# A change to a kernel

A Trainium2 kernel in raw Bass. Each change is traced through the code before it is run; then its result is given, and at the end why.

## The inputs

From the reference program:

~~~python
kernel_name = 'mk_prb_d1_jaxref_r8_455eb1'
~~~

The reference program's inputs, by name, type and shape:

~~~text
L0_attn_hidden_states: float32 [1, 1024, 512]
L0_attn_in_proj_w: float32 [18560, 512]
L0_attn_conv_w: float32 [10240, 1, 4]
L0_attn_conv_b: float32 [10240]
L0_attn_dt_bias: float32 [128]
L0_attn_A_log: float32 [128]
L0_attn_D: float32 [128]
L0_attn_norm_w: float32 [8192]
L0_attn_out_proj_w: float32 [512, 8192]
L0_ffn_c1_w: float32 [16, 512]
L0_ffn_c2_w: float32 [1792, 16]
L0_ffn_w1: float32 [1792, 512]
L0_ffn_w2t: float32 [1792, 512]
~~~

## The kernel

This version passes the check below. Parts that the changes do not touch are left out, as marked.

~~~python
from contextlib import ExitStack
import concourse.bass as bass
from concourse import mybir
F32 = mybir.dt.float32
BF16 = mybir.dt.bfloat16
F32R = mybir.dt.float32r
ALU = mybir.AluOpType
ACT = mybir.ActivationFunctionType
AX = mybir.AxisListType
P = 128
L = 1024
HID = 512
KT = HID // P
NH = 128
HD = 64
DIN = NH * HD
G = 8
N = 128
CW = 4
HG = NH // G
GC = HG * HD
XT = GC // P
WT = XT + 2
HALVES = 2
TH = L // HALVES
CH = TH // P
NT = L // P
EPS = 1e-5
INTER = 1792
BLK = 32
NB = INTER // BLK
RANK = 16
FT = INTER // P
FN = INTER // 4
TABS = 4
CREDIT = 4
TILES = [([0], [1]), ([2], [3]), ([4], []), ([], [5]), ([], [6, 7]), ([8], [9])]
LOADS = [[4, 5], [6, 7], [8], [9], [10, 11], [12, 13]]
AHEAD = 4
SLOTS = CH + 2
TURN_TILES = [([], [])] * (SLOTS - 1) + [([], list(range(WT)))]
TURN_LOADS = [[]] * (SLOTS - 1) + [list(range(AHEAD, WT + AHEAD))]
def bc(ap, axis, shape):
    return ap.unsqueeze(axis).broadcast_to(shape)
def build(nc, hidden, wz, wx, wdt, cw, cb, dt_bias, a_log, d_skip, norm_w, wout, c1, c2, w1, w2, out):
    sets = ExitStack()
    with sets:
        def sb(ctx, name, shape, dt=F32):
            return ctx.enter_context(nc.sbuf_tensor(name, shape, dt))
        def pb(ctx, name, shape, dt=F32):
            return ctx.enter_context(nc.psum_tensor(name, shape, dt))
        def sem(name):
            return sets.enter_context(nc.semaphore(name))
        cs_dram = nc.dram_tensor("cs_scratch", [NT, NH, P], F32, kind="Internal").ap()
        tab_dram = nc.dram_tensor("tab_scratch", [HALVES, G, P, TABS * CH * HG], F32, kind="Internal").ap()
        cst_dram = nc.dram_tensor("csj_scratch", [HALVES, G, P, CH * HG], F32, kind="Internal").ap()
        state_dram = nc.dram_tensor("state_scratch", [G, P, GC], F32, kind="Internal").ap()
        xn_dram = nc.dram_tensor("xn_scratch", [2, P, 2 * TH], F32, kind="Internal").ap()
        rest_dram = nc.dram_tensor("rest_scratch", [P, CH * HID], F32, kind="Internal").ap()
        halo_dram = nc.dram_tensor("halo_scratch", [G, P, WT * (CW - 1)], F32, kind="Internal").ap()
# ... lines 61 to 72 left out
def prologue(nc, sb, sem, banks, xn_dram, xnp, acc, ident, upper, epsc, hidden, wdt, dt_bias, a_log, c1, c2, w1, w2,
             cs_dram, tab_dram, cst_dram, rest_dram, wx, wxs, d_wx):
    TT = G * HG
    with ExitStack() as ctx:
# ... lines 77 to 136 left out
        def residual(t):
            return acc[:, t, :] if t < CH else rest[:, t - CH, :]
        def normed(t):
            return (xnz if t < CH else xn1)[:, :, (t % CH) * P:(t % CH + 1) * P]
        block = ctx.enter_context(nc.Block())
        @block.sync
        def _(sp):
            for t in range(NT):
                sp.dma_start(residual(t), hidden[t * P:(t + 1) * P, :]).then_inc(s_hid[t], 16)
            sp.dma_start(wdts[:], wdt).then_inc(s_w["dt"], 16)
            sp.dma_start(dtb[:], bc(dt_bias, 0, [P, NH])).then_inc(s_w["dt"], 16)
            sp.dma_start(aneg[:], bc(a_log, 0, [P, NH])).then_inc(s_w["dt"], 16)
            sp.dma_start(c1s[:], c1).then_inc(s_w["c"], 16)
            sp.dma_start(c2s[:], c2).then_inc(s_w["c"], 16)
            sp.dma_start(w1s[:], w1).then_inc(s_w["w1"], 16)
            for name, part in (("w2b", slice(7, FT)), ("w2a", slice(0, 7))):
                sp.dma_start(w2s[:, part], w2[:, part]).then_inc(s_w[name], 16)
            for t in range(2):
                sp.dma_start(wxs[:, t], wx[t]).then_inc(d_wx[t], 16)
            sp.wait_ge(s_xnT, NT)
            sp.dma_start(xn_dram.rearrange("a p f -> p a f"), xn1[:].rearrange("p (a k) t -> p a (k t)", a=2)
                         ).then_inc(s_late, 16)
            sp.wait_ge(s_csT, 2)
            sp.dma_start(cs_dram.rearrange("t h p -> h t p"), csT[:]).then_inc(s_spill, 16)
            for half in range(HALVES):
                sp.wait_ge(s_tab, 5 * (half + 1))
                sp.dma_start(tab_dram[half].rearrange("g p f -> p g f"),
                             tabs[:].rearrange("p g a c h -> p g (a c h)")).then_inc(s_spill, 16)
                sp.dma_start(cst_dram[half].rearrange("g p f -> p g f"),
                             csj[:].rearrange("p g c h -> p g (c h)")).then_inc(s_spill, 16)
                sp.wait_ge(s_spill, 16 * (1 + 2 * (half + 1)))
            sp.wait_ge(s_add, NT)
            sp.dma_start(rest_dram, rest[:].rearrange("p c n -> p (c n)")).then_inc(s_spill, 16)
            sp.wait_ge(s_spill, 16 * (2 + 2 * HALVES))
            sp.wait_ge(s_late, 16)
        @block.gpsimd
        def _(pool):
            pool.memset(ident[:], 0.0).then_inc(s_pool, 1)
            pool.memset(upper[:], 1.0).then_inc(s_pool, 1)
            pool.memset(epsc[:], EPS).then_inc(s_const, 1)
            pool.wait_ge(s_pool, 2)
            pool.affine_select(out=ident[:], in_=ident[:], compare_op=ALU.not_equal, fill=1.0, base=0,
                               pattern=[[-1, P]], channel_multiplier=1).then_inc(s_const, 1)
            pool.affine_select(out=upper[:, 0, :], in_=upper[:, 0, :], compare_op=ALU.is_ge, fill=0.0, base=0,
                               pattern=[[1, P]], channel_multiplier=-1).then_inc(s_const, 1)
            pool.iota(ramp[:], pattern=[[-1, BLK]], base=BLK, channel_multiplier=0,
                      allow_small_or_imprecise_dtypes=True).then_inc(s_const, 1)
            pool.wait_ge(s_part, 1)
            pool.tensor_tensor(xnp[:, 1], xnz[:], xnp[:, 0], ALU.subtract).then_inc(s_part, 1)
        @block.scalar
        def _(act):
            act.wait_ge(s_const, 4)
            act.wait_ge(s_bn, 2 * NT)
            act.activation(rstd[:], mv[:, :, 1], ACT.Sqrt, bias=epsc[:, 0:1]).then_inc(s_std, 1)
            for t in range(NT):
                act.wait_ge(s_xt, t + 1)
                act.activation(normed(t),
                               banks[t % 2][:, 0:HID].rearrange("p (k c) -> p k c", k=KT),
                               ACT.Copy).then_inc(s_xnT, 1)
            act.activation(xnp[:, 0], xnz[:], ACT.Copy).then_inc(s_part, 1)
            act.wait_ge(s_w["dt"], 48)
            act.activation(aneg[:], aneg[:], ACT.Exp).then_inc(s_dact, 1)
            act.wait_ge(s_sp, 1)
            act.activation(av[:], av[:], ACT.Exp).then_inc(s_dact, 1)
            act.wait_ge(s_sp, 2)
            act.activation(tot[:], tot[:], ACT.Ln).then_inc(s_dact, 1)
            for half in range(2):
                act.wait_ge(s_r, half + 1)
                act.activation(tT[:, half * 512:(half + 1) * 512], banks[3][0:RANK, half * 512:(half + 1) * 512],
                               ACT.Copy).then_inc(s_rc, 1)
            for half in range(HALVES):
                act.wait_ge(s_csm, NT + half + 1)
                act.activation(csT[:, half * CH:(half + 1) * CH, :],
                               banks[1][:, half * 512:(half + 1) * 512].rearrange("p (t c) -> p t c", t=CH),
                               ACT.Copy).then_inc(s_csT, 1)
            def tables(half):
                c0, c1_ = half * CH, (half + 1) * CH
                act.wait_ge(s_cs, 3 * NT + 1)
                if half:
                    act.wait_ge(s_spill, 16 * (1 + 2 * half))
                for k, src in ((1, cs), (2, av), (3, tot)):
                    act.activation(tabs[:, :, k].rearrange("p g c h -> p c g h"),
                                   src[:, c0:c1_, :].rearrange("p c (g h) -> p c g h", g=G),
                                   ACT.Exp).then_inc(s_tab, 1)
            tables(0)
            for t in range(NT):
                for n, b in enumerate((1, 0)):
                    act.wait_ge(s_ht, 2 * t + n + 1)
                    if t:
                        act.wait_ge(s_o, t)
                    act.activation(hmT[:, 7 * b:7 * b + 7, :],
                                   banks[b][:, 0:7 * P].rearrange("p (f c) -> p f c", f=7),
                                   ACT.Copy).then_inc(s_htc, 1)
                if t == 0:
                    tables(1)
# ... lines 232 to 285 left out
            def tables(half):
                c0, c1_ = half * CH, (half + 1) * CH
                dt_half = dt[:, c0:c1_, :].rearrange("p c (g h) -> p c g h", g=G)
                if half:
                    dve.wait_ge(s_spill, 16 * (1 + 2 * half))
                dve.wait_ge(s_tab, 5 * half + 3)
                for c in range(CH):
                    dve.tensor_copy(tabs[:, :, 0, c, :], dt_half[:, c])
                    dve.tensor_copy(csj[:, :, c, :], cs[:, c0 + c, :].rearrange("p (g h) -> p g h", g=G))
                    last = dve.tensor_tensor(tabs[:, :, 2, c, :], tabs[:, :, 2, c, :], dt_half[:, c], ALU.mult)
                last.then_inc(s_tab, 2)
# ... lines 297 to 334 left out
        def _(pe):
# ... lines 336 to 358 left out
            def inner(t):
                for b in (1, 0):
                    for f in (3, 2) if b else (1, 0):
                        if t and f == 0:
                            pe.wait_ge(s_add, t)
                        for k in range(KT):
                            last = pe.matmul(banks[2 + f // 2][:, (f % 2) * 512:(f % 2) * 512 + FN],
                                             normed(t)[:, k, :], w1s[:, k, f * FN:(f + 1) * FN],
                                             start=k == 0, stop=k == KT - 1)
                    last.then_inc(s_h, 1)
            def gate(t, b):
                for f in (2 * b, 2 * b + 1):
                    last = pe.matmul(banks[b][:, (f % 2) * 512:(f % 2) * 512 + FN], tT[:, t * P:(t + 1) * P],
                                     c2s[:, f * FN:(f + 1) * FN], start=True, stop=True)
                last.then_inc(s_in, 1)
# ... lines 374 to 394 left out
            for t in range(NT):
# ... lines 396 to 403 left out
                for n, b in enumerate((1, 0)):
                    pe.wait_ge(s_htc, 2 * t + n + 1)
                    if t + 1 < NT:
                        gate(t + 1, b)
                    pe.wait_ge(s_w["w2b" if b else "w2a"], 16)
                    for f in range(7 * b, 7 * b + 7):
                        last = pe.matmul(banks[2][:, 0:HID], hmT[:, f, :], w2s[:, f, :],
                                         start=f == 7, stop=f == 6)
                last.then_inc(s_o, 1)
def scan(nc, sb, sem, banks, wxs, d_wx, xn_dram, xnp, acc, ident, upper, epsc, wz, wx, cw, cb, d_skip, norm_w, wout,
         cs_dram, tab_dram, cst_dram, rest_dram, state_dram, halo_dram, out):
    with ExitStack() as ctx:
        xT = [sb(ctx, f"xT{p}", [P, WT, TH]) for p in range(2)]
        wxp = sb(ctx, "wxp", [P, 2, 2, KT, P], F32R)
        stage = sb(ctx, "stage", [P, GC])
        wzp = sb(ctx, "wzp", [P, 2, KT, GC], F32R)
        wos = sb(ctx, "wos", [P, XT, HID])
        nws = sb(ctx, "nws", [P, XT])
        raw = sb(ctx, "raw", [P, 2, CW - 1 + TH])
        conv = sb(ctx, "conv", [P, 2, TH])
        cws = sb(ctx, "cws", [P, 2, WT, CW])
        cbs = sb(ctx, "cbs", [P, 2, WT])
        halo = sb(ctx, "halo", [P, 2, WT, CW - 1])
# ... lines 427 to 429 left out
        M = [sb(ctx, f"M{b}", [P, HG, P]) for b in range(2)]
# ... lines 431 to 444 left out
        d_cw = [sem(f"d_cw{p}") for p in range(2)]
        d_halo_in = [sem(f"d_halo_in{p}") for p in range(2)]
# ... lines 447 to 450 left out
        wz_hi, wz_lo = sem("wz_hi"), sem("wz_lo")
        w_hi, w_lo = sem("w_hi"), sem("w_lo")
        d_out, d_acc_in = sem("d_out"), sem("d_acc_in")
        tile_mm, tile_raw, tile_tap, tile_conv, tile_silu = (
            sem(x) for x in ("tile_mm", "tile_raw", "tile_tap", "tile_conv", "tile_silu"))
        conv_step = sem("conv_step")
        g_mm, z_mm, xt_mm, yd_mm, st_mm, yo_mm, yt_mm, o_mm = (
            sem(x) for x in ("g_mm", "z_mm", "xt_mm", "yd_mm", "st_mm", "yo_mm", "yt_mm", "o_mm"))
        z_gate, x_tok, m_exp, y_sq, y_rn, yT_cp, rn_step = (
            sem(x) for x in ("z_gate", "x_tok", "m_exp", "y_sq", "y_rn", "yT_cp", "rn_step"))
        m_sub, x_dec, x_d, y_sum = (sem(x) for x in ("m_sub", "x_dec", "x_d", "y_sum"))
        m_hi, m_min, m_lo, x_hi, x_lo = (sem(x) for x in ("m_hi", "m_min", "m_lo", "x_hi", "x_lo"))
        g_cp, x_dt, m_mul, st_dec, st_up, y_off, y_dg, y_gate, o_acc = (
            sem(x) for x in ("g_cp", "x_dt", "m_mul", "st_dec", "st_up", "y_off", "y_dg", "y_gate", "o_acc"))
        st_zero, wo_norm, halo_zero = sem("st_zero"), sem("wo_norm"), sem("halo_zero")
        passed = sem("passed")
        tileb = banks[0]
        zb, xb, yb = banks[1], banks[2], banks[3]
        def done(count, k):
            return count + (k + 1 + CREDIT)
        def splits(half, i, p, t):
            return t + 2 < WT or half < HALVES - 1 or not isinstance(i, int)
        def plan(half, nhalf):
            return (TURN_TILES, TURN_LOADS) if (half, nhalf) == (0, 1) else (TILES, LOADS)
        def units(eng, body, first_tiles):
            if first_tiles:
                for t in range(WT):
                    first_tiles(t)
            for half in range(HALVES):
                with eng.Fori(0, G // 2 - 1) as i:
                    for p in range(2):
                        body(half, i, p, half)
                for p in range(2):
                    body(half, G // 2 - 1, p, half if p == 0 else half + 1)
        def counts(eng, half, i, p):
            pair = i + half * (G // 2)
            if not isinstance(pair, int):
                pair = eng.snap(pair)
            u = pair * 2 + p
            return pair, u, pair * (2 * CH) + p * CH, pair * (2 * WT) + (p + 1) * WT
        block = ctx.enter_context(nc.Block())
        def group_of_next(half, i, p):
            g = i * 2 + p + 1
            return g % G if isinstance(g, int) else g
        @block.sync
        def _(sp):
            sp.sem_inc(d_state_out, 16)
            def load_tile(w0, par, g, t):
                w = par * WT + t
                row = g * WT + t
                if isinstance(row, int):
                    row %= G * WT
                sp.wait_ge(w_lo, done(w0, t - 2))
                sp.dma_start(wxs[:, w % 2], wx[row]).then_inc(d_wx[w % 2], 16)
            def load_conv(g, par, nhalf, w0):
                sp.wait_ge(tile_conv, done(w0, -1))
                sp.dma_start(cws[:, par], cw[g]).then_inc(d_cw[par], 16)
                sp.dma_start(cbs[:, par], cb[g]).then_inc(d_cw[par], 16)
                if nhalf == 1:
                    sp.dma_start(halo[:, par].rearrange("p t c -> p (t c)"), halo_dram[g]).then_inc(d_halo_in[par], 16)
            def load_tab(g, par, half):
                sp.dma_start(tab[:, par].rearrange("p a c h -> p (a c h)"), tab_dram[half, g]).then_inc(d_tab[par], 16)
                sp.dma_start(csj[:, par].rearrange("p c h -> p (c h)"), cst_dram[half, g]).then_inc(d_tab[par], 16)
                sp.dma_start(dsk[:, par], bc(d_skip[g], 0, [P, HG])).then_inc(d_tab[par], 16)
            def load_cs(q0, half, g, c):
                sp.wait_ge(m_lo, done(q0, c - 2))
                sp.wait_ge(m_hi, done(q0, c - 2))
                sp.dma_start(M[c % 2][:],
                             cs_dram[half * CH + c, bass.ds(g * HG, HG), :].unsqueeze(0).broadcast_to([P, HG, P])
                             ).then_inc(d_cs[c % 2], 16)
            def load_gate(n, g, k):
                if k or not isinstance(n, int):
                    sp.wait_ge(wz_lo, n + k)
                sp.dma_start(stage[:], wz[g, :, k]).then_inc(d_wz, 16)
            def leave(half, q0, c):
                t = half * CH + c
                sp.wait_ge(o_acc, done(q0, c))
                sp.dma_start(out[t * P:(t + 1) * P, :], acc[:, c, :]).then_inc(d_out, 16)
                if half == 0:
                    sp.wait_ge(d_out, 16 * (c + 1))
                    sp.dma_start(acc[:, c, :], rest_dram[:, c * HID:(c + 1) * HID]).then_inc(d_acc_in, 16)
# ... lines 532 to 540 left out
            def body(half, i, p, nhalf):
# ... lines 542 to 546 left out
                for s in range(SLOTS):
# ... lines 548 to 554 left out
                            sp.wait_ge(st_up, done(q0, -1))
                            sp.dma_start(state[:, 0], state_dram[g]).then_inc(d_state_in, 16)
                    if s == 0 and half == 0:
                        sp.wait_ge(tile_tap, done(w0, -1))
                        sp.dma_start(halo_dram[g], halo[:, p].rearrange("p t c -> p (t c)")).then_inc(d_halo_out, 16)
                    if s == 1:
                        after = half * G + (g if isinstance(g, int) else 0) + 2
# ... lines 562 to 605 left out
        def _(pe):
            for s in (tile_mm, g_mm, z_mm, xt_mm, yd_mm, st_mm, yo_mm, yt_mm, o_mm):
                pe.sem_inc(s, CREDIT)
            def project(w0, par, t):
                w = par * WT + t
                pe.wait_ge(w_lo, done(w0, t))
                pe.wait_ge(tile_raw, done(w0, t - 2))
                for k in range(KT):
                    for a, b in ((0, 0), (0, 1), (1, 0)):
                        last = pe.matmul(tileb[:, (w % 2) * 512:(w % 2) * 512 + TH], wxp[:, w % 2, a, k, :],
                                         xnp[:, b, k, :], start=k == 0 and a + b == 0, stop=k == KT - 1 and a == 1)
                last.then_inc(tile_mm, 1)
            def body(half, i, p, nhalf):
                _, u, q0, w0 = counts(pe, half, i, p)
                def project_next(ts):
                    if nhalf == 1 and half == 0 and ts:
                        pe.wait_ge(xn_lo, 2)
                    if nhalf < HALVES:
                        for t in ts:
                            project(w0, 1 - p, t)
                tiles, loads = plan(half, nhalf)
                for s in range(SLOTS):
                    if s < CH:
                        tok = slice(s * P, (s + 1) * P)
                        if s == 0:
                            pe.wait_ge(tile_silu, done(w0, 1 - WT))
                        pe.wait_ge(y_dg, done(q0, max(s - 2, -1)))
                        pe.wait_ge(g_cp, done(q0, s - 1))
# ... lines 634 to 700 left out
                    if s < CH:
                        if s:
                            pe.wait_ge(st_up, done(q0, s - 1))
                        else:
                            pe.wait_ge(yT_cp, done(q0, -1))
                            pe.wait_ge(tile_silu, done(w0, -1))
                        for k in range(XT):
                            last = pe.transpose(xb[:, k * P:(k + 1) * P], xT[p][:, 2 + k, tok], ident[:])
# ... lines 709 to 723 left out
            units(pe, body, lambda t: project(0, 0, t))
        @block.scalar
        def _(act):
            for s in (tile_raw, tile_silu, z_gate, x_tok, m_exp, y_sq, y_rn, yT_cp, m_hi, w_hi):
                act.sem_inc(s, CREDIT)
            act.wait_ge(halo_zero, 1)
            def copy_raw(w0, par, t):
                w = par * WT + t
                act.wait_ge(tile_mm, done(w0, t))
                act.wait_ge(tile_conv, done(w0, t - 2))
                act.wait_ge(tile_tap, done(w0, t - 2))
                act.activation(raw[:, w % 2, CW - 1:], tileb[:, (w % 2) * 512:(w % 2) * 512 + TH],
                               ACT.Copy).then_inc(tile_raw, 1)
            def split(pair, w0, par, t):
                w = par * WT + t
                act.wait_ge(d_wx[w % 2], (pair * WT + (w // 2 + 1)) * 16)
                act.wait_ge(tile_mm, done(w0, t - 2))
                act.activation(wxp[:, w % 2, 0], wxs[:, w % 2], ACT.Copy).then_inc(w_hi, 1)
            def silu_tile(w0, q0, par, t):
                w = par * WT + t
                act.wait_ge(tile_conv, done(w0, t))
                if q0 is not None:
                    act.wait_ge(yo_mm, done(q0, -1))
                act.activation(xT[par][:, t, :], conv[:, w % 2, :], ACT.Silu).then_inc(tile_silu, 1)
            def split_gate(n, z0, k):
                act.wait_ge(d_wz, (n + (k + 1)) * 16)
                if k == 0 and z0 is not None:
                    act.wait_ge(z_mm, done(z0, CH - 1))
                act.activation(wzp[:, 0, k], stage[:], ACT.Copy).then_inc(wz_hi, 1)
            def decay(q0, c):
                act.wait_ge(m_min, done(q0, c))
                act.activation(M[c % 2][:], M[c % 2][:], ACT.Exp).then_inc(m_exp, 1)
            def first(t):
                if t == 0:
                    split(0, 0, 0, 0)
                    split(0, 0, 0, 1)
                copy_raw(0, 0, t)
                split(0, 0, 0, t + 2)
                if t:
                    silu_tile(0, None, 0, t - 1)
                if t >= WT - KT:
                    split_gate(0, None, t - (WT - KT))
                if t == WT - 1:
                    silu_tile(0, None, 0, t)
                    decay(0, 0)
            def body(half, i, p, nhalf):
# ... lines 770 to 774 left out
                for s in range(SLOTS):
                    if more and s <= CH:
                        for t in tiles[s][0]:
                            copy_raw(w0, 1 - p, t)
                            if splits(half, i, p, t):
                                split(npair, w0, 1 - p, t + 2)
                    if s >= 2:
                        c = s - 2
                        act.wait_ge(yt_mm, done(q0, c))
                        act.wait_ge(o_mm, done(q0, c - 1))
                        act.activation(yT[:].rearrange("p k c -> p (k c)"), xb[:], ACT.Copy).then_inc(yT_cp, 1)
                    if more and s > CH:
                        split_gate((u + 1) * KT, q0, 2)
                    if more and s > CH:
                        for t in tiles[s][0]:
                            copy_raw(w0, 1 - p, t)
                            if splits(half, i, p, t):
                                split(npair, w0, 1 - p, t + 2)
                    if more and s >= CH:
                        if turn and s == CH:
                            act.wait_ge(z_mm, done(q0, CH - 1))
                            for n in range(2):
                                act.wait_ge(d_stage, 16 * (n + 1))
                                act.activation(xnp[:, 0, 2 * n:2 * n + 2].rearrange("p k t -> p (k t)"), stage[:],
                                               ACT.Copy).then_inc(xn_hi, 1)
                        if s == CH:
                            split_gate((u + 1) * KT, q0, 0)
                    if s < CH:
                        act.wait_ge(m_mul, done(q0, s))
                        act.wait_ge(yd_mm, done(q0, s - 1))
                        act.activation(Mp[:, 0], M[s % 2][:], ACT.Copy).then_inc(m_hi, 1)
                    if s >= 2:
                        c = s - 2
                        act.wait_ge(y_gate, done(q0, c))
                        act.wait_ge(o_acc, done(q0, c - 4))
                        act.wait_ge(x_lo, done(q0, min(s - 1, CH - 1)))
                        act.activation(xdt[:], y[:], ACT.Square, accum_out=ssq[:, c:c + 1]).then_inc(y_sq, 1)
                        act.wait_ge(y_sq, done(q0, c))
                        act.activation(rn[:, c:c + 1], ssq[:, c:c + 1], ACT.Ln, scale=1.0 / GC,
                                       bias=epsc[:, 0:1]).then_inc(rn_step, 1)
                        act.wait_ge(rn_step, q0 + (c + 1))
                        act.activation(rn[:, c:c + 1], rn[:, c:c + 1], ACT.Exp, scale=-0.5).then_inc(y_rn, 1)
                    if more and s > CH:
                        split_gate((u + 1) * KT, q0, 3)
# ... lines 819 to 825 left out
                    if s < CH:
                        act.wait_ge(xt_mm, done(q0, s))
                        act.wait_ge(y_dg, done(q0, s - 2))
                        act.wait_ge(y_sum, done(q0, s - 2))
                        act.activation(xtok[:, s % 2], xb[:], ACT.Copy).then_inc(x_tok, 1)
                    if more and s == CH:
                        split_gate((u + 1) * KT, q0, 1)
                    if more:
                        for t in tiles[s][1]:
                            copy_raw(w0, 1 - p, t)
                            if splits(half, i, p, t):
                                split(npair, w0, 1 - p, t + 2)
                            if turn and t:
# ... lines 839 to 844 left out
                    if s < CH:
                        act.wait_ge(z_mm, done(q0, s))
                        act.wait_ge(y_gate, done(q0, s - 1))
                        act.activation(gates[:], zb[:], ACT.Silu).then_inc(z_gate, 1)
            units(act, body, first)
        @block.gpsimd
        def _(pool):
            for s in (w_lo, tile_tap, m_sub, x_dec, x_d, y_sum):
                pool.sem_inc(s, CREDIT)
            pool.memset(raw[:], 0.0).then_inc(halo_zero, 1)
            pool.wait_ge(halo_zero, 1)
            def ready(eng):
                eng.sem_inc(passed, 1)
            def tap(pair, w0, par, half, t):
                w = par * WT + t
                if t == 0:
                    pool.wait_ge(d_cw[par], (pair + 1) * 32)
                    if half == 1:
                        pool.wait_ge(d_halo_in[par], (pair + (1 - G // 2)) * 16)
                pool.wait_ge(tile_raw, done(w0, t))
                pool.wait_ge(tile_silu, done(w0, t - 2))
                ready(pool)
                if half == 0:
                    pool.tensor_copy(halo[:, par, t, :], raw[:, w % 2, TH:])
                else:
                    pool.tensor_copy(raw[:, w % 2, 0:CW - 1], halo[:, par, t, :])
                pool.tensor_scalar(conv[:, w % 2], raw[:, w % 2, CW - 1:], cws[:, par, t, CW - 1:CW],
                                   cbs[:, par, t:t + 1], ALU.mult, ALU.add).then_inc(tile_tap, 1)
            def split(w0, par, t):
                w = par * WT + t
                pool.wait_ge(w_hi, done(w0, t))
                pool.tensor_tensor(wxp[:, w % 2, 1], wxs[:, w % 2], wxp[:, w % 2, 0], ALU.subtract).then_inc(w_lo, 1)
            def subtract(u, q0, par, c):
                pool.wait_ge(d_cs[c % 2], (u * (CH // 2) + (c // 2 + 1)) * 16)
                pool.tensor_tensor(M[c % 2][:], M[c % 2][:], bc(csj[:, par, c], 2, [P, HG, P]),
                                   ALU.subtract).then_inc(m_sub, 1)
            def first(t):
                if t == 0:
                    split(0, 0, 0)
                    split(0, 0, 1)
                tap(0, 0, 0, 0, t)
                split(0, 0, t + 2)
                if t == WT - 1:
                    pool.wait_ge(d_tab[0], 48)
                    subtract(0, 0, 0, 0)
            def body(half, i, p, nhalf):
# ... lines 891 to 894 left out
                for s in range(SLOTS):
                    if more:
                        for t in tiles[s][0]:
                            tap(npair, w0, 1 - p, nhalf, t)
                            if splits(half, i, p, t):
                                split(w0, 1 - p, t + 2)
                    if s < CH - 1:
                        subtract(u, q0, p, s + 1)
                    elif s == CH and more:
                        pool.wait_ge(d_tab[1 - p], (npair + 1) * 48)
                        subtract(u + 1, q0 + CH, 1 - p, 0)
                    if 1 <= s <= CH:
                        c = s - 1
                        pool.wait_ge(y_off, done(q0, c))
                        pool.wait_ge(y_dg, done(q0, c))
                        pool.tensor_tensor(y[:], y[:], xtok[:, c % 2], ALU.add).then_inc(y_sum, 1)
                    if more:
                        for t in tiles[s][1]:
                            tap(npair, w0, 1 - p, nhalf, t)
                            if splits(half, i, p, t):
                                split(w0, 1 - p, t + 2)
                    if s < CH:
                        pool.wait_ge(x_tok, done(q0, s))
                        pool.wait_ge(st_mm, done(q0, s - 1))
                        pool.tensor_tensor(xdec[:].rearrange("p (h d) -> p h d", h=HG),
                                           xtok[:, s % 2].rearrange("p (h d) -> p h d", h=HG),
                                           bc(tab[:, p, 2, s], 2, [P, HG, HD]), ALU.mult).then_inc(x_dec, 1)
                        pool.wait_ge(x_dt, done(q0, s))
                        pool.wait_ge(x_dec, done(q0, s))
                        pool.tensor_tensor(xtok[:, s % 2].rearrange("p (h d) -> p h d", h=HG),
                                           xtok[:, s % 2].rearrange("p (h d) -> p h d", h=HG),
                                           bc(dsk[:, p], 2, [P, HG, HD]), ALU.mult).then_inc(x_d, 1)
                    if s == 0 and half == 0:
                        pool.wait_ge(st_up, done(q0, -1))
                        pool.wait_ge(d_state_out, (u + 1) * 16)
                        ready(pool)
                        pool.memset(state[:, 0], 0.0).then_inc(st_zero, 1)
                    if s == 1:
                        pool.wait_ge(d_wo, (u + 1) * 32)
                        ready(pool)
                        for k in range(XT):
                            last = pool.tensor_scalar(wos[:, k, :], wos[:, k, :], nws[:, k:k + 1], 1.0,
                                                      ALU.mult, ALU.mult)
                        last.then_inc(wo_norm, 1)
            units(pool, body, first)
        @block.vector
        def _(dve):
            for s in (tile_conv, g_cp, x_dt, m_mul, st_up, y_off, y_dg, y_gate, o_acc,
                      m_min, m_lo, x_hi, x_lo):
                dve.sem_inc(s, CREDIT)
            def convolve(w0, par, t):
                w = par * WT + t
                dve.wait_ge(tile_tap, done(w0, t))
                for k in range(CW - 1):
                    if k:
                        dve.wait_ge(conv_step, w0 * 2 + (2 * t + k))
                    last = dve.scalar_tensor_tensor(out=conv[:, w % 2], in0=raw[:, w % 2, k:k + TH],
                                                    scalar=cws[:, par, t, k:k + 1], in1=conv[:, w % 2],
                                                    op0=ALU.mult, op1=ALU.add)
                    last.then_inc(conv_step if k < CW - 2 else tile_conv, 1)
            def split_gate(n, k):
                dve.wait_ge(wz_hi, n + (k + 1))
                dve.tensor_tensor(wzp[:, 1, k], stage[:], wzp[:, 0, k], ALU.subtract).then_inc(wz_lo, 1)
            def bound(q0, c):
                dve.wait_ge(m_sub, done(q0, c))
                dve.tensor_scalar(M[c % 2][:], M[c % 2][:], 0.0, None, ALU.min).then_inc(m_min, 1)
            def take_state(q0, half, p, c):
                dve.wait_ge(st_mm, done(q0, c))
                dve.wait_ge(st_dec, q0 + (c + 1))
                if half == HALVES - 1 and c == CH - 1:
                    dve.sem_inc(st_up, 1)
                else:
                    dve.tensor_tensor(state[:, (c + 1) % 2], xb[:], state[:, (c + 1) % 2],
                                      ALU.add).then_inc(st_up, 1)
                dve.wait_ge(yo_mm, done(q0, c))
                dve.wait_ge(yt_mm, done(q0, c - 1))
                dve.wait_ge(y_sq, done(q0, c - 1))
                dve.tensor_tensor(y[:].rearrange("p (h d) -> p h d", h=HG),
                                  zb[:].rearrange("p (h d) -> p h d", h=HG),
                                  bc(tab[:, p, 1, c], 2, [P, HG, HD]), ALU.mult).then_inc(y_off, 1)
            def add_out(q0, half, c):
                if half == 1:
                    dve.wait_ge(d_acc_in, 16 * (c + 1))
                dve.wait_ge(o_mm, done(q0, c))
                dve.wait_ge(y_rn, done(q0, c))
                dve.wait_ge(o_acc, done(q0, c - 1))
                dve.scalar_tensor_tensor(out=acc[:, c, :], in0=zb[:, 0:HID], scalar=rn[:, c:c + 1],
                                         in1=acc[:, c, :], op0=ALU.mult, op1=ALU.add).then_inc(o_acc, 1)
            def first(t):
                convolve(0, 0, t)
                if t >= WT - KT:
                    split_gate(0, t - (WT - KT))
                if t == WT - 1:
                    bound(0, 0)
            def body(half, i, p, nhalf):
# ... lines 990 to 993 left out
                for s in range(SLOTS):
                    if s < CH:
                        if s == 0:
                            dve.wait_ge(d_tab[p], (pair + 1) * 48)
                        dve.wait_ge(g_mm, done(q0, s))
                        dve.wait_ge(st_mm, done(q0, s - 2))
                        dve.tensor_tensor(gb[:, s % 2].rearrange("p a c -> p (a c)"), yb[:, 0:2 * P],
                                          upper[:].rearrange("p a c -> p (a c)"), ALU.mult).then_inc(g_cp, 1)
                    if s < CH:
                        dve.wait_ge(m_exp, done(q0, s))
                        dve.wait_ge(g_cp, done(q0, s))
                        dve.tensor_tensor(M[s % 2][:], M[s % 2][:], bc(gb[:, s % 2, 0, :], 1, [P, HG, P]),
                                          ALU.mult).then_inc(m_mul, 1)
                    if 1 <= s <= CH:
                        c = s - 1
                        if c == 0 and half == 0:
                            dve.wait_ge(st_zero, u + 1)
                        if c == 0 and half == 1:
                            dve.wait_ge(d_state_in, (u + (1 - G)) * 16)
# ... lines 1013 to 1016 left out
                        else:
                            dve.tensor_tensor(state[:, (c + 1) % 2].rearrange("p (h d) -> p h d", h=HG),
                                              state[:, c % 2].rearrange("p (h d) -> p h d", h=HG),
                                              bc(tab[:, p, 3, c], 2, [P, HG, HD]), ALU.mult).then_inc(st_dec, 1)
                    if more and s > CH:
                        split_gate((u + 1) * KT, 2)
                    if more and s != 1:
                        for t in tiles[s][0]:
                            convolve(w0, 1 - p, t)
                    if 1 <= s <= CH:
                        c = s - 1
                        dve.wait_ge(yd_mm, done(q0, c))
                        dve.wait_ge(x_d, done(q0, c))
                        dve.tensor_tensor(xtok[:, c % 2], yb[:], xtok[:, c % 2], ALU.add).then_inc(y_dg, 1)
                    if s == 1:
                        take_state(q0, half, p, 0)
                    if more and s == 1:
                        for t in tiles[s][0]:
                            convolve(w0, 1 - p, t)
                    if s < CH:
                        dve.wait_ge(m_hi, done(q0, s))
                        dve.tensor_tensor(Mp[:, 1], M[s % 2][:], Mp[:, 0], ALU.subtract).then_inc(m_lo, 1)
                    if s < CH - 1:
# ... lines 1040 to 1056 left out
                    if s < CH:
                        dve.wait_ge(x_tok, done(q0, s))
                        dve.wait_ge(x_lo, done(q0, s - 1))
                        dve.wait_ge(y_sq, done(q0, max(s - 2, -1)))
                        dve.tensor_tensor(xdt[:].rearrange("p (h d) -> p h d", h=HG),
                                          xtok[:, s % 2].rearrange("p (h d) -> p h d", h=HG),
                                          bc(tab[:, p, 0, s], 2, [P, HG, HD]), ALU.mult).then_inc(x_dt, 1)
                        dve.wait_ge(x_dt, done(q0, s))
                        dve.wait_ge(yd_mm, done(q0, s - 1))
# ... lines 1066 to 1068 left out
                    if 1 <= s <= CH:
                        c = s - 1
                        dve.wait_ge(y_sum, done(q0, c))
                        dve.wait_ge(z_gate, done(q0, c))
                        dve.tensor_tensor(y[:], y[:], gates[:], ALU.mult).then_inc(y_gate, 1)
                    if more:
                        for t in tiles[s][1]:
                            convolve(w0, 1 - p, t)
            units(dve, body, first)
def kernel(**inputs):
    import numpy as np
    import concourse.bacc as bacc
    from concourse.bass_utils import run_bass_kernel_spmd
    def arr(name):
        return np.asarray(inputs["L0_" + name])
    w = arr("attn_in_proj_w")
    def by_group(a):
        rest = a.shape[1:]
        x = a[:DIN].reshape(G, XT, P, *rest)
        b = a[DIN:DIN + G * N].reshape(G, 1, P, *rest)
        c = a[DIN + G * N:DIN + 2 * G * N].reshape(G, 1, P, *rest)
        return np.concatenate([b, c, x], axis=1)
    conv_dim = DIN + 2 * G * N
    arrays = {
        "hidden": arr("attn_hidden_states").reshape(L, HID),
        "wz": w[:DIN].reshape(G, GC, KT, P).transpose(0, 3, 2, 1),
        "wx": by_group(w[DIN:DIN + conv_dim]).reshape(G * WT, P, KT, P).transpose(0, 3, 2, 1),
        "wdt": w[DIN + conv_dim:].reshape(NH, KT, P).transpose(2, 1, 0),
        "cw": by_group(arr("attn_conv_w").reshape(conv_dim, CW)).transpose(0, 2, 1, 3),
        "cb": by_group(arr("attn_conv_b")).transpose(0, 2, 1),
        "dt_bias": arr("attn_dt_bias"),
        "a_log": arr("attn_A_log"),
        "d_skip": arr("attn_D").reshape(G, HG),
        "norm_w": arr("attn_norm_w").reshape(G, XT, P).transpose(0, 2, 1),
        "wout": arr("attn_out_proj_w").reshape(HID, G, XT, P).transpose(1, 3, 2, 0),
        "c1": arr("ffn_c1_w").reshape(RANK, KT, P).transpose(2, 1, 0),
        "c2": arr("ffn_c2_w").transpose(1, 0),
        "w1": arr("ffn_w1").reshape(INTER, KT, P).transpose(2, 1, 0),
        "w2": arr("ffn_w2t").reshape(FT, P, HID).transpose(1, 0, 2),
    }
    arrays = {k: np.ascontiguousarray(v) for k, v in arrays.items()}
    nc = bacc.Bacc("TRN2", target_bir_lowering=False, num_devices=1)
    args = [nc.dram_tensor(k, v.shape, mybir.dt.from_np(v.dtype), kind="ExternalInput").ap() for k, v in arrays.items()]
    out = nc.dram_tensor("out", (L, HID), F32, kind="ExternalOutput").ap()
    build(nc, *args, out)
    r = run_bass_kernel_spmd(nc, [arrays], core_ids=[0])
    return r.results[0]["out"].reshape(1, L, HID)
~~~

## The check

Each version is built for the chip and then run in the instruction-level simulator with its race detector on. The run must end, and the outputs must be finite and agree with the reference within bounds. A version can fail by a data race, a semaphore race, a deadlock, NaN or inf, wrong values, a read of memory that it has not written, or a refusal by the build. The simulator fills memory that was never written with NaN and refuses most reads of bytes that still belong to an earlier tile.

## Change 1, to the kernel above

~~~diff
--- before.py
+++ after.py
@@ -34,6 +34,7 @@
 FN = INTER // 4
 TABS = 4
 CREDIT = 4
+CB = 4
 TILES = [([0], [1]), ([2], [3]), ([4], []), ([], [5]), ([], [6, 7]), ([8], [9])]
 LOADS = [[4, 5], [6, 7], [8], [9], [10, 11], [12, 13]]
 AHEAD = 4
@@ -419,8 +420,7 @@
         wzp = sb(ctx, "wzp", [P, 2, KT, GC], F32R)
         wos = sb(ctx, "wos", [P, XT, HID])
         nws = sb(ctx, "nws", [P, XT])
-        raw = sb(ctx, "raw", [P, 2, CW - 1 + TH])
-        conv = sb(ctx, "conv", [P, 2, TH])
+        conv = sb(ctx, "conv", [P, CB, TH])
         cws = sb(ctx, "cws", [P, 2, WT, CW])
         cbs = sb(ctx, "cbs", [P, 2, WT])
         halo = sb(ctx, "halo", [P, 2, WT, CW - 1])
@@ -451,8 +451,8 @@
         wz_hi, wz_lo = sem("wz_hi"), sem("wz_lo")
         w_hi, w_lo = sem("w_hi"), sem("w_lo")
         d_out, d_acc_in = sem("d_out"), sem("d_acc_in")
-        tile_mm, tile_raw, tile_tap, tile_conv, tile_silu = (
-            sem(x) for x in ("tile_mm", "tile_raw", "tile_tap", "tile_conv", "tile_silu"))
+        tile_mm, tile_tap, tile_conv, tile_silu = (
+            sem(x) for x in ("tile_mm", "tile_tap", "tile_conv", "tile_silu"))
         conv_step = sem("conv_step")
         g_mm, z_mm, xt_mm, yd_mm, st_mm, yo_mm, yt_mm, o_mm = (
             sem(x) for x in ("g_mm", "z_mm", "xt_mm", "yd_mm", "st_mm", "yo_mm", "yt_mm", "o_mm"))
@@ -462,7 +462,7 @@
         m_hi, m_min, m_lo, x_hi, x_lo = (sem(x) for x in ("m_hi", "m_min", "m_lo", "x_hi", "x_lo"))
         g_cp, x_dt, m_mul, st_dec, st_up, y_off, y_dg, y_gate, o_acc = (
             sem(x) for x in ("g_cp", "x_dt", "m_mul", "st_dec", "st_up", "y_off", "y_dg", "y_gate", "o_acc"))
-        st_zero, wo_norm, halo_zero = sem("st_zero"), sem("wo_norm"), sem("halo_zero")
+        st_zero, wo_norm = sem("st_zero"), sem("wo_norm")
         passed = sem("passed")
         tileb = banks[0]
         zb, xb, yb = banks[1], banks[2], banks[3]
@@ -555,7 +555,7 @@
                             sp.wait_ge(st_up, done(q0, -1))
                             sp.dma_start(state[:, 0], state_dram[g]).then_inc(d_state_in, 16)
                     if s == 0 and half == 0:
-                        sp.wait_ge(tile_tap, done(w0, -1))
+                        sp.wait_ge(tile_conv, done(w0, -1))
                         sp.dma_start(halo_dram[g], halo[:, p].rearrange("p t c -> p (t c)")).then_inc(d_halo_out, 16)
                     if s == 1:
                         after = half * G + (g if isinstance(g, int) else 0) + 2
@@ -609,7 +609,7 @@
             def project(w0, par, t):
                 w = par * WT + t
                 pe.wait_ge(w_lo, done(w0, t))
-                pe.wait_ge(tile_raw, done(w0, t - 2))
+                pe.wait_ge(tile_conv, done(w0, t - 2))
                 for k in range(KT):
                     for a, b in ((0, 0), (0, 1), (1, 0)):
                         last = pe.matmul(tileb[:, (w % 2) * 512:(w % 2) * 512 + TH], wxp[:, w % 2, a, k, :],
@@ -724,16 +724,18 @@
             units(pe, body, lambda t: project(0, 0, t))
         @block.scalar
         def _(act):
-            for s in (tile_raw, tile_silu, z_gate, x_tok, m_exp, y_sq, y_rn, yT_cp, m_hi, w_hi):
+            for s in (tile_tap, tile_silu, z_gate, x_tok, m_exp, y_sq, y_rn, yT_cp, m_hi, w_hi):
                 act.sem_inc(s, CREDIT)
-            act.wait_ge(halo_zero, 1)
-            def copy_raw(w0, par, t):
+            def tap(pair, w0, par, half, t):
                 w = par * WT + t
+                if t == 0:
+                    act.wait_ge(d_cw[par], (pair + 1) * 32)
+                    if half == 1:
+                        act.wait_ge(d_halo_in[par], (pair + (1 - G // 2)) * 16)
                 act.wait_ge(tile_mm, done(w0, t))
-                act.wait_ge(tile_conv, done(w0, t - 2))
-                act.wait_ge(tile_tap, done(w0, t - 2))
-                act.activation(raw[:, w % 2, CW - 1:], tileb[:, (w % 2) * 512:(w % 2) * 512 + TH],
-                               ACT.Copy).then_inc(tile_raw, 1)
+                act.wait_ge(tile_silu, done(w0, t - CB))
+                act.activation(conv[:, w % CB], tileb[:, (w % 2) * 512:(w % 2) * 512 + TH], ACT.Identity,
+                               scale=cws[:, par, t, CW - 1:CW], bias=cbs[:, par, t:t + 1]).then_inc(tile_tap, 1)
             def split(pair, w0, par, t):
                 w = par * WT + t
                 act.wait_ge(d_wx[w % 2], (pair * WT + (w // 2 + 1)) * 16)
@@ -744,7 +746,7 @@
                 act.wait_ge(tile_conv, done(w0, t))
                 if q0 is not None:
                     act.wait_ge(yo_mm, done(q0, -1))
-                act.activation(xT[par][:, t, :], conv[:, w % 2, :], ACT.Silu).then_inc(tile_silu, 1)
+                act.activation(xT[par][:, t, :], conv[:, w % CB, :], ACT.Silu).then_inc(tile_silu, 1)
             def split_gate(n, z0, k):
                 act.wait_ge(d_wz, (n + (k + 1)) * 16)
                 if k == 0 and z0 is not None:
@@ -757,7 +759,7 @@
                 if t == 0:
                     split(0, 0, 0, 0)
                     split(0, 0, 0, 1)
-                copy_raw(0, 0, t)
+                tap(0, 0, 0, 0, t)
                 split(0, 0, 0, t + 2)
                 if t:
                     silu_tile(0, None, 0, t - 1)
@@ -775,7 +777,7 @@
                 for s in range(SLOTS):
                     if more and s <= CH:
                         for t in tiles[s][0]:
-                            copy_raw(w0, 1 - p, t)
+                            tap(npair, w0, 1 - p, nhalf, t)
                             if splits(half, i, p, t):
                                 split(npair, w0, 1 - p, t + 2)
                     if s >= 2:
@@ -787,7 +789,7 @@
                         split_gate((u + 1) * KT, q0, 2)
                     if more and s > CH:
                         for t in tiles[s][0]:
-                            copy_raw(w0, 1 - p, t)
+                            tap(npair, w0, 1 - p, nhalf, t)
                             if splits(half, i, p, t):
                                 split(npair, w0, 1 - p, t + 2)
                     if more and s >= CH:
@@ -832,7 +834,7 @@
                         split_gate((u + 1) * KT, q0, 1)
                     if more:
                         for t in tiles[s][1]:
-                            copy_raw(w0, 1 - p, t)
+                            tap(npair, w0, 1 - p, nhalf, t)
                             if splits(half, i, p, t):
                                 split(npair, w0, 1 - p, t + 2)
                             if turn and t:
@@ -849,27 +851,10 @@
             units(act, body, first)
         @block.gpsimd
         def _(pool):
-            for s in (w_lo, tile_tap, m_sub, x_dec, x_d, y_sum):
+            for s in (w_lo, m_sub, x_dec, x_d, y_sum):
                 pool.sem_inc(s, CREDIT)
-            pool.memset(raw[:], 0.0).then_inc(halo_zero, 1)
-            pool.wait_ge(halo_zero, 1)
             def ready(eng):
                 eng.sem_inc(passed, 1)
-            def tap(pair, w0, par, half, t):
-                w = par * WT + t
-                if t == 0:
-                    pool.wait_ge(d_cw[par], (pair + 1) * 32)
-                    if half == 1:
-                        pool.wait_ge(d_halo_in[par], (pair + (1 - G // 2)) * 16)
-                pool.wait_ge(tile_raw, done(w0, t))
-                pool.wait_ge(tile_silu, done(w0, t - 2))
-                ready(pool)
-                if half == 0:
-                    pool.tensor_copy(halo[:, par, t, :], raw[:, w % 2, TH:])
-                else:
-                    pool.tensor_copy(raw[:, w % 2, 0:CW - 1], halo[:, par, t, :])
-                pool.tensor_scalar(conv[:, w % 2], raw[:, w % 2, CW - 1:], cws[:, par, t, CW - 1:CW],
-                                   cbs[:, par, t:t + 1], ALU.mult, ALU.add).then_inc(tile_tap, 1)
             def split(w0, par, t):
                 w = par * WT + t
                 pool.wait_ge(w_hi, done(w0, t))
@@ -882,7 +867,6 @@
                 if t == 0:
                     split(0, 0, 0)
                     split(0, 0, 1)
-                tap(0, 0, 0, 0, t)
                 split(0, 0, t + 2)
                 if t == WT - 1:
                     pool.wait_ge(d_tab[0], 48)
@@ -895,7 +879,6 @@
                 for s in range(SLOTS):
                     if more:
                         for t in tiles[s][0]:
-                            tap(npair, w0, 1 - p, nhalf, t)
                             if splits(half, i, p, t):
                                 split(w0, 1 - p, t + 2)
                     if s < CH - 1:
@@ -910,7 +893,6 @@
                         pool.tensor_tensor(y[:], y[:], xtok[:, c % 2], ALU.add).then_inc(y_sum, 1)
                     if more:
                         for t in tiles[s][1]:
-                            tap(npair, w0, 1 - p, nhalf, t)
                             if splits(half, i, p, t):
                                 split(w0, 1 - p, t + 2)
                     if s < CH:
@@ -942,15 +924,23 @@
             for s in (tile_conv, g_cp, x_dt, m_mul, st_up, y_off, y_dg, y_gate, o_acc,
                       m_min, m_lo, x_hi, x_lo):
                 dve.sem_inc(s, CREDIT)
-            def convolve(w0, par, t):
+            def convolve(w0, par, half, t):
                 w = par * WT + t
+                bank = tileb[:, (w % 2) * 512:(w % 2) * 512 + TH]
                 dve.wait_ge(tile_tap, done(w0, t))
+                if half == 0:
+                    dve.tensor_copy(halo[:, par, t, :], bank[:, TH - (CW - 1):])
                 for k in range(CW - 1):
+                    back = CW - 1 - k
                     if k:
                         dve.wait_ge(conv_step, w0 * 2 + (2 * t + k))
-                    last = dve.scalar_tensor_tensor(out=conv[:, w % 2], in0=raw[:, w % 2, k:k + TH],
-                                                    scalar=cws[:, par, t, k:k + 1], in1=conv[:, w % 2],
+                    last = dve.scalar_tensor_tensor(out=conv[:, w % CB, back:], in0=bank[:, 0:TH - back],
+                                                    scalar=cws[:, par, t, k:k + 1], in1=conv[:, w % CB, back:],
                                                     op0=ALU.mult, op1=ALU.add)
+                    if half == 1:
+                        last = dve.scalar_tensor_tensor(out=conv[:, w % CB, 0:back], in0=halo[:, par, t, k:],
+                                                        scalar=cws[:, par, t, k:k + 1], in1=conv[:, w % CB, 0:back],
+                                                        op0=ALU.mult, op1=ALU.add)
                     last.then_inc(conv_step if k < CW - 2 else tile_conv, 1)
             def split_gate(n, k):
                 dve.wait_ge(wz_hi, n + (k + 1))
@@ -981,7 +971,7 @@
                 dve.scalar_tensor_tensor(out=acc[:, c, :], in0=zb[:, 0:HID], scalar=rn[:, c:c + 1],
                                          in1=acc[:, c, :], op0=ALU.mult, op1=ALU.add).then_inc(o_acc, 1)
             def first(t):
-                convolve(0, 0, t)
+                convolve(0, 0, 0, t)
                 if t >= WT - KT:
                     split_gate(0, t - (WT - KT))
                 if t == WT - 1:
@@ -1022,7 +1012,7 @@
                         split_gate((u + 1) * KT, 2)
                     if more and s != 1:
                         for t in tiles[s][0]:
-                            convolve(w0, 1 - p, t)
+                            convolve(w0, 1 - p, nhalf, t)
                     if 1 <= s <= CH:
                         c = s - 1
                         dve.wait_ge(yd_mm, done(q0, c))
@@ -1032,7 +1022,7 @@
                         take_state(q0, half, p, 0)
                     if more and s == 1:
                         for t in tiles[s][0]:
-                            convolve(w0, 1 - p, t)
+                            convolve(w0, 1 - p, nhalf, t)
                     if s < CH:
                         dve.wait_ge(m_hi, done(q0, s))
                         dve.tensor_tensor(Mp[:, 1], M[s % 2][:], Mp[:, 0], ALU.subtract).then_inc(m_lo, 1)
@@ -1073,7 +1063,7 @@
                         dve.tensor_tensor(y[:], y[:], gates[:], ALU.mult).then_inc(y_gate, 1)
                     if more:
                         for t in tiles[s][1]:
-                            convolve(w0, 1 - p, t)
+                            convolve(w0, 1 - p, nhalf, t)
             units(dve, body, first)
 def kernel(**inputs):
     import numpy as np
~~~

### Trace

1. Hunks in order.
 - `CB = 4` is new.
 - `raw` [P,2,515] goes, and `conv` grows from 2 to 4 slots of 512 fp32.
 - Semaphores `tile_raw` and `halo_zero` go.
 - SP's halo store waits `tile_conv` instead of `tile_tap`.
 - PE `project` waits `tile_conv` instead of `tile_raw`.
 - ACT: `copy_raw` becomes `tap`, an Identity from `tileb` into `conv[:, w % CB]` with pointer scale and bias. ACT now owns `tile_tap` and its credit. `silu_tile` reads `w % CB`.
 - Pool loses the memset and `tap`.
 - DVE `convolve` reads the PSUM bank with shifts, copies the halo out (half 0) or adds halo terms (half 1).
 - Call sites change to match.

2. Space and names. `raw` frees 2*515*4 = 4120 bytes per partition and `conv` adds 2*512*4 = 4096, so the sum falls by 24. No printed line still names `raw`, `tile_raw` or `halo_zero`. Body and build are partly left out.

3. Arithmetic. The old sum was `raw[k:k+TH]*cw[k]`, with `raw` holding three halo columns and then the tile. For k=0, back=3: `conv[3:]` takes `bank[0:509]`, and `conv[0:3]` takes `halo[0:3]`. For k=1, back=2: `conv[2:]` takes `bank[0:510]`, and `conv[0:2]` takes `halo[1:3]`. For k=2, back=1: `conv[1:]` takes `bank[0:511]`, and `conv[0:1]` takes `halo[2:3]`. Lengths match. Tap 3 plus bias is the ACT Identity. In half 0 the halo was zero, and omitting it gives the same sum. The halo saved is `bank[509:512]`, formerly `raw[512:515]`, the same three columns.

4. Operand legality. ACT may read PSUM, and the Trainium skill's ScalarE page computes func(scale*in+bias) with both as per-partition pointers. Each new `scalar_tensor_tensor` on DVE has one PSUM input at most (`bank`), the rest in SBUF from partition 0; two PSUM tensor inputs never occur. Output `conv` is SBUF fp32, and `out` and `in1` are identical patterns, so no shifted overlap arises. Pool touches no PSUM.

5. Slots of `conv`. WT = 10, so w runs 0..19 over two parities, and 20 % 4 = 0. Par 0 t=9 is slot 1, par 1 t=0 is w=10, slot 2; w=19 is slot 3 and the next w=0 is slot 0. The reuse distance is always four tiles. `act.wait_ge(tile_silu, done(w0, t - CB))`: for w0=0, t=0 needs 1, t=3 needs 4 (credit 4), t=4 needs 5, which is silu(0). In `first`, silu(0) is issued at t=1, before tap(4). In the body the silu calls are partly hidden. Formerly `copy_raw(t)` waited `tile_tap(t-2)`, and that tap waited silu(t-4), so silu(t-4) must already stand ahead of this place on ACT. No self-wait.

6. PSUM ownership. Does PE overwrite a bank that DVE still reads? project(t) writes bank w%2 after `tile_conv` done(t-2): with w0=0, t=2 needs 5, the full convolve(0), which itself followed tap(0). ACT tap(t+2) needs `tile_mm(t+2)`, hence tile_conv(t), so ACT and DVE never read one bank together; t and t+1 use different 2 KiB banks. Closed by the PE wait.

7. DVE's own chain. In half 1 only the halo instruction carries `conv_step`; main k=0 has no increment. Main k=1 reads `conv[2:]`, written by both k=0 instructions. The halo instruction is the later of the two on an in-order queue. The Trainium skill says ScalarE, VectorE and GpSimdE queues are strict FIFO; the prologue's `last.then_inc(s_tab, 2)` covers several DVE writes in the same way. Inside one k the two outputs are disjoint. The counts hold: two `conv_step` increments per tile, wait `w0*2 + 2t + k`, so tile 0 waits 1, 2 and tile 10 waits 21, 22. The halo copy precedes the increment of `tile_conv` on the same queue.

8. Halo ordering. The store now waits `tile_conv` done(w0,-1), after all ten copies. Reads in half 1 need `d_halo_in`: ACT waits it before tap(0), whose `tile_tap` DVE waits. For `npair` = 4 the value is (4-3)*16 = 16. Is a rewrite of `halo[par]` in half 0 ordered behind the store that reads it? The `d_halo_out` wait lies in lines left out. Formerly Pool wrote after `d_cw`; now ACT waits `d_cw` and DVE follows `tile_tap`. Anything Pool learned otherwise before tap(0) precedes split(0) and split(1) of that unit up to slot 5 of the previous body, or sits at slot 5's end with no wait between; `w_lo` carries that to PE, `tile_mm`, ACT and DVE. So the earlier order survives.

9. Removed waits. Pool's `tap` waited `d_cw`, `d_halo_in`, `tile_raw`, `tile_silu`, each now replaced on ACT. The two `ready(pool)` signals per body that remain are unaffected; no printed line waits `passed`. `cws` and `cbs` reloads wait `tile_conv` done(w0,-1), which follows both ACT's and DVE's reads. That also orders the next `d_cw` increments after ACT's wait.

10. Deadlock by the earlier `d_cw` wait on ACT. ACT now stops at the head of slot 0 until `load_conv` lands, before it issues `m_hi(0)`. Could SP have to pass `load_cs(q0, c=2)` first, waiting m_hi(0) and m_lo(0)? DVE issues m_lo(0) after convolve(0) in slot 0, which always needed that `load_conv`, so such an order would already have locked. Likewise `load_tile` t=4 waits w_lo(2), which Pool used to issue after tap(0). `load_conv` itself waits only the previous unit's tiles.

11. Deadlock by the stronger PE wait. project(2), slot 1, needs convolve(0), DVE slot 0. project(3) needs convolve(1), the end of DVE slot 0, which wants x_tok(0) and the xdt work of slot 0. project(4), slot 2, needs convolve(2), slot 1, after take_state(0). project(7), slot 4, needs convolve(5), end of slot 3; project(8) and (9), slot 5, need 6 and 7, end of slot 4, after y_gate(3). Each points to an earlier slot. PE's exact order is left out, but the slot structure of DVE consumes PE results no later than that slot. At the turn all ten are consecutive: convolve(0) needs tap(0), each the first of the ten on its engine, and tap(0) needs project(0), so convolve(0) cannot need project(2) or later PE work.

12. Semaphores. `tile_tap` has ACT alone as source, four credits plus one per tile; DVE waits 5 for tile 0. `tile_conv` stays with DVE. The `pair` argument on ACT is the `npair` that `split` already uses with the same meaning (`pair * WT` loads), so (npair+1)*32 agrees.

13. Weighing: no fault follows from the printed lines. The riskiest new access is DVE's long read of `bank` against PE's next project, closed by `pe.wait_ge(tile_conv, done(w0, t - 2))`. Residual risk lies in PE and SP order in the hidden lines, where a deadlock would be the likely form. The forecast is a pass.

Verdict before the run: it passes the check (chance of passing: 83 in 100).

### Result

The version passed the check. It also gave the right result on a Trainium2 chip.

## Why change 1 passed

A near version deadlocked:

~~~text
DeadlockException: Deadlock detected!
simulate(): machine quiescent with 9 timeline(s) still parked — deadlock:
  Core 0: ACT waits for an instruction of its own.
  The program has branches, so an instruction said to be still to come may never run.
  Core 0: ACT is stuck at I-7833 (Activation, kernel.py:736): tile_silu (Sem169) is 20 and must be >= 21. ACT I-7623 (Activation, kernel.py:748) adds 1 on each pass of its loop, and ACT is stuck in that loop at I-7833; 69 more instructions would add to it.
[cut]
~~~

From that version to this one:

~~~diff
--- before.py
+++ after.py
@@ -35,4 +35,5 @@
 TABS = 4
 CREDIT = 4
+CB = 4
 TILES = [([0], [1]), ([2], [3]), ([4], []), ([], [5]), ([], [6, 7]), ([8], [9])]
 LOADS = [[4, 5], [6, 7], [8], [9], [10, 11], [12, 13]]
@@ -420,5 +421,5 @@
         wos = sb(ctx, "wos", [P, XT, HID])
         nws = sb(ctx, "nws", [P, XT])
-        conv = sb(ctx, "conv", [P, 2, TH])
+        conv = sb(ctx, "conv", [P, CB, TH])
         cws = sb(ctx, "cws", [P, 2, WT, CW])
         cbs = sb(ctx, "cbs", [P, 2, WT])
@@ -733,6 +734,6 @@
                         act.wait_ge(d_halo_in[par], (pair + (1 - G // 2)) * 16)
                 act.wait_ge(tile_mm, done(w0, t))
-                act.wait_ge(tile_silu, done(w0, t - 2))
-                act.activation(conv[:, w % 2], tileb[:, (w % 2) * 512:(w % 2) * 512 + TH], ACT.Identity,
+                act.wait_ge(tile_silu, done(w0, t - CB))
+                act.activation(conv[:, w % CB], tileb[:, (w % 2) * 512:(w % 2) * 512 + TH], ACT.Identity,
                                scale=cws[:, par, t, CW - 1:CW], bias=cbs[:, par, t:t + 1]).then_inc(tile_tap, 1)
             def split(pair, w0, par, t):
@@ -746,5 +747,5 @@
                 if q0 is not None:
                     act.wait_ge(yo_mm, done(q0, -1))
-                act.activation(xT[par][:, t, :], conv[:, w % 2, :], ACT.Silu).then_inc(tile_silu, 1)
+                act.activation(xT[par][:, t, :], conv[:, w % CB, :], ACT.Silu).then_inc(tile_silu, 1)
             def split_gate(n, z0, k):
                 act.wait_ge(d_wz, (n + (k + 1)) * 16)
@@ -934,10 +935,10 @@
                     if k:
                         dve.wait_ge(conv_step, w0 * 2 + (2 * t + k))
-                    last = dve.scalar_tensor_tensor(out=conv[:, w % 2, back:], in0=bank[:, 0:TH - back],
-                                                    scalar=cws[:, par, t, k:k + 1], in1=conv[:, w % 2, back:],
+                    last = dve.scalar_tensor_tensor(out=conv[:, w % CB, back:], in0=bank[:, 0:TH - back],
+                                                    scalar=cws[:, par, t, k:k + 1], in1=conv[:, w % CB, back:],
                                                     op0=ALU.mult, op1=ALU.add)
                     if half == 1:
-                        last = dve.scalar_tensor_tensor(out=conv[:, w % 2, 0:back], in0=halo[:, par, t, k:],
-                                                        scalar=cws[:, par, t, k:k + 1], in1=conv[:, w % 2, 0:back],
+                        last = dve.scalar_tensor_tensor(out=conv[:, w % CB, 0:back], in0=halo[:, par, t, k:],
+                                                        scalar=cws[:, par, t, k:k + 1], in1=conv[:, w % CB, 0:back],
                                                         op0=ALU.mult, op1=ALU.add)
                     last.then_inc(conv_step if k < CW - 2 else tile_conv, 1)
~~~

The easiest break was the move of `tap` from Pool to ACT, the engine that also issues the Silu that frees a `conv` slot. With two slots the near version needs `act.wait_ge(tile_silu, done(w0, t - 2))`.

The message shows I-7833, whose line is that `tap` activation, with `tile_silu` at 20 and needing 21. `done(w0, t - 2)` is `w0 + t + 3`, so 21 at `w0` = 10 is t = 8. Twenty is 4 credits, 10 Silus from `first` and tiles 0 to 5 of the next unit. Silu(6), issued by the same line 748 as I-7623, comes later on ACT, so ACT waits for its own instruction.

Four slots make the wait `done(w0, t - CB)`: tile 8 needs Silu(4), 19, and tile 9 needs 20. Both are met at 20.

The old kernel had Pool wait for Silu(t-2), so ACT could go on to it. On ACT, `copy_raw(t)` waited for tap(t-2), which waited for Silu(t-4): exactly the new distance, hence already met in ACT's order. The rule comes from the code and the message: an in-order engine cannot wait for an instruction that it issues later.

The trace in hindsight. Step 5 decided it: the old chain from `copy_raw(t)` through tap(t-2) to Silu(t-4) proves the new wait is met without seeing the hidden Silu calls.

Step 9 is false in "The two `ready(pool)` signals per body": the one at `s == 0 and half == 0` is skipped in half 1, which leaves one. Nothing printed waits on `passed`.

Step 8 rests on left-out `d_halo_out` lines, and its path through `w_lo` is partly a guess. Steps 10 and 11 rest on SP and PE order partly left out; step 12 on the left-out `npair`. Step 7 leans on queue order for completion of the earlier write. The pass settles these in the simulator; the chip run adds a right result there.

To carry over. When a buffer's refill moves to the engine that also issues the read freeing its slot, check that the freeing instruction stands earlier in that engine's own order at the widest lag, and size the slots to that lag.
